# A change to a kernel

A Trainium2 kernel in raw Bass. Each change is traced through the code before it is run; then its result is given, and at the end why.

## The inputs

From the reference program:

~~~python
kernel_name = 'mk_conv_preact_d1_conv_nchw512_e91004'
_drawn_inputs = setup_inputs
def setup_inputs(seed: int = 0):
    np.random.seed(seed)
    _w = jnp.asarray
    def _rec_inputs():
        import jax
        import jax.numpy as jnp
        _gk = jax.random.key(seed)
        x = -7.109e-05 + 0.9999 * jax.random.normal(jax.random.fold_in(_gk, 1), (2, 512, 256, 256), jnp.float32)
        return x
    x = _rec_inputs()
    def _L0_conv_setup():
        import jax, jax.numpy as jnp
        import numpy as np
        B, C, H, W = (2, 512, 256, 256)
        EPS = 1e-05
        def _dwconv(x, k):
            return jax.lax.conv_general_dilated(x, k, window_strides=(1, 1), padding='VALID', dimension_numbers=('NCHW', 'OIHW', 'NCHW'), feature_group_count=x.shape[1])
        def _bn_relu(y, gamma, beta):
            m = jnp.mean(y, axis=(0, 2, 3), keepdims=True)
            v = jnp.var(y, axis=(0, 2, 3), keepdims=True)
            yn = (y - m) * jax.lax.rsqrt(v + EPS)
            return jax.nn.relu(yn * gamma.reshape(1, -1, 1, 1) + beta.reshape(1, -1, 1, 1))
        key = jax.random.key(seed)
        ks = jax.random.split(key, 11)
        inp = {'x': jax.random.normal(ks[0], (B, C, H, W), dtype=jnp.float32), 'w1': jax.random.normal(ks[1], (C, 1, H, 1), dtype=jnp.float32) * 0.05, 'w2': jax.random.normal(ks[2], (C, 1, 1, W), dtype=jnp.float32) * 0.05, 'g1': jax.random.uniform(ks[3], (C,), dtype=jnp.float32) + 0.5, 'b1': jax.random.normal(ks[4], (C,), dtype=jnp.float32) * 0.1, 'g2': jax.random.uniform(ks[5], (C,), dtype=jnp.float32) + 0.5, 'b2': jax.random.normal(ks[6], (C,), dtype=jnp.float32) * 0.1, 'lw1': jax.random.normal(ks[7], (2 * C, C), dtype=jnp.float32) * 0.02, 'lb1': jax.random.normal(ks[8], (2 * C,), dtype=jnp.float32) * 0.02, 'lw2': jax.random.normal(ks[9], (C, 2 * C), dtype=jnp.float32) * 0.02, 'lb2': jax.random.normal(ks[10], (C,), dtype=jnp.float32) * 0.02}
        return inp
    _L0_conv_all = _L0_conv_setup()
    _L0_conv_in = {k: v for k, v in _L0_conv_all.items() if k in ('w1', 'w2', 'g1', 'b1', 'g2', 'b2', 'lw1', 'lb1', 'lw2', 'lb2', )}
    del _L0_conv_all
    return {
        "x": x,
        "L0_conv_w1": _L0_conv_in["w1"],
        "L0_conv_w2": _L0_conv_in["w2"],
        "L0_conv_g1": _L0_conv_in["g1"],
        "L0_conv_b1": _L0_conv_in["b1"],
        "L0_conv_g2": _L0_conv_in["g2"],
        "L0_conv_b2": _L0_conv_in["b2"],
        "L0_conv_lw1": _L0_conv_in["lw1"],
        "L0_conv_lb1": _L0_conv_in["lb1"],
        "L0_conv_lw2": _L0_conv_in["lw2"],
        "L0_conv_lb2": _L0_conv_in["lb2"],
    }
def setup_inputs(seed=0):
    import zlib
    import numpy as np
    out = dict(_drawn_inputs(seed))
    spreads = {}
    factors = {'L0_conv_w1': 3.719,
     'L0_conv_w2': 181.262,
     'L0_conv_g1': 8.0,
     'L0_conv_b1': 17.115,
     'L0_conv_b2': 8.0,
     'L0_conv_lb1': 200.0,
     'L0_conv_lb2': 200.0,
     'L0_conv_g2': 8.0}
    for name, (base, spread) in spreads.items():
        noise = np.random.default_rng([zlib.crc32(name.encode()), seed]).standard_normal(out[name].shape)
        drawn = base * np.exp(spread * noise) if base else spread * noise
        out[name] = jnp.asarray(drawn.astype(out[name].dtype))
    for name, factor in factors.items():
        out[name] = (out[name] * factor).astype(out[name].dtype)
    return out
~~~

## The kernel

This version passes the check below. Parts that the changes do not touch are left out, as marked.

~~~python
import concourse.bass as bass
from concourse import mybir
from contextlib import ExitStack
P = 128
B, C, H, W = 2, 512, 256, 256
G = 32
CG = C // G
E = P // CG
JR = H // E
JH = JR // 2
UNITS = 2 * G
S = 9
HALF = JH * W
QG = 4
Q = G // QG
GB = P // CG
HID = 2 * C
HT = HID // P
CT = C // P
GROUP_N = CG * H * W
BN_N = B * W
EPS = 1e-5
POOL_ROWS = 3
DVE_ROWS = JH - POOL_ROWS
SET = 4
SETS = 4
LEFT = 32
FIRST = UNITS // 2
FG = G // 2
FQ = Q // 2
RING3 = 19
KEPT = 4
HELD = 5
REWORK = FIRST - KEPT
REWORK_AT = list(range(FIRST + 1, UNITS - 6)) + [UNITS - 5, UNITS - 3]
ACT_SCALES = G - 3
LAST_ORDER = list(range(UNITS - HELD, UNITS)) + list(range(UNITS - HELD))
def position(u, b):
    return 2 * u + b if u < FIRST else 4 * (u // 2) + 2 * b + u % 2
SEQUENCE = sorted(((u, b) for u in range(UNITS) for b in range(B)), key=lambda h: position(*h))
def filters_before(u, b):
    return u + 1 if u < FIRST else position(u, b) + 1 - FIRST
def slot_of(u, b):
    if u < RING3:
        return u % 3 + 4 * b
    if u < FIRST:
        return u % 4 + 4 * b
    if b == 0:
        return (4, 5, 0, 1)[u % 4]
    return {UNITS - 5: 2, UNITS - 2: 4, UNITS - 1: 5}.get(u, 6 + u % 2)
def rework_slot(r):
    return (8, 2, 3)[r % 3]
def last_slot(i):
    return (2, 6, 7, 4, 5, 3, 8, 0, 1)[i % S]
LOADS = [[] for _ in range(S)]
STORES = [[] for _ in range(S)]
for _u, _b in SEQUENCE[:2 * FIRST]:
    LOADS[slot_of(_u, _b)].append(("x", _u, _b))
for _u in range(FIRST - KEPT, FIRST):
    STORES[slot_of(_u, 0)].append(("x", _u, 0))
for _r in range(REWORK):
    LOADS[rework_slot(_r)].append(("re", _r))
    STORES[rework_slot(_r)].append(("re", _r))
for _u, _b in SEQUENCE[2 * FIRST:]:
    LOADS[slot_of(_u, _b)].append(("x", _u, _b))
    if _b == 0:
        STORES[slot_of(_u, 0)].append(("x", _u, 0))
for _i in range(UNITS):
    if _i >= HELD:
        LOADS[last_slot(_i)].append(("last", _i))
    STORES[last_slot(_i)].append(("last", _i))
def landed(slot, key):
    return 16 * (LOADS[slot].index(key) + 1)
def written(slot, key):
    return 16 * (STORES[slot].index(key) + 1)
def conv_preact(nc, x, w1, w2, g1, b1, g2, b2, w2_rows, lw1, lb1, lw2, lb2, out):
    f32 = mybir.dt.float32
    bf16 = mybir.dt.bfloat16
    ALU = mybir.AluOpType
    ACT = mybir.ActivationFunctionType
    AX = mybir.AxisListType
    x_v = x.rearrange("b (g c) (e j) w -> g (c e) b (j w)", c=CG, e=E)
    out_v = out.rearrange("b (g c) (e j) w -> g (c e) b (j w)", c=CG, e=E)
    with ExitStack() as ctx:
        def sb(name, shape, dt=f32):
            return ctx.enter_context(nc.sbuf_tensor(name, shape, dt))
        def pb(name):
            return ctx.enter_context(nc.psum_tensor(name, [P, 512], f32))
        def sem(name):
            return ctx.enter_context(nc.semaphore(name))
        xs = sb("xs", [P, S, HALF])
        lw1_sb = xs[:, 3].rearrange("p (t o k) -> p t o k", t=CT, o=HT)
        lw2_sb = xs[:, 7].rearrange("p (o c) -> p o c", o=HT)
        taps = sb("taps", [P, 2, JR, 2 * CG])
        w1_sb = sb("w1_sb", [P, G, JR])
        w2_c = sb("w2_c", [P, CT, W])
        w2_copy = sb("w2_copy", [P, 2, W])
        spread = sb("spread", [P, GB, P])
        prod = sb("prod", [P, B, POOL_ROWS, W])
        tree = sb("tree", [P, 2, B, POOL_ROWS, LEFT])
        mul_junk = sb("mul_junk", [P, 2, SET, W], mybir.dt.float8e5)
        sq_junk = sb("sq_junk", [P, HALF], mybir.dt.float8e5)
        mixed = sb("mixed", [P, CT, C])
        z = sb("z", [P, 2, B * W])
        w2_sb = z[:].rearrange("p i n -> p (i n)").rearrange("p (g j) -> p g j", g=G)
        prob = z[0:1, 0, :]
        own = sb("own", [P, CG])
        own2 = sb("own2", [P, 2, 2 * CG])
        fold4 = sb("fold4", [P, 32])
        sel = sb("sel", [P, 2, E, 2 * CG])
        ident = sb("ident", [P, P])
        sum_rows = sb("sum_rows", [P, 2, QG, CG])
        row_mask = sb("row_mask", [P, 2])
        share = sb("share", [P, 1])
        one = sb("one", [1, 1])
        minus_half = sb("minus_half", [P, QG * B + B])
        eps = sb("eps", [P, 2])
        same = sb("same", [P, P])
        block_mask = sb("block_mask", [P, GB])
        y2s = sb("y2s", [P, 2 * QG, B, JR])
        affine_in = sb("affine_in", [P, 4, G])
        affine = sb("affine", [P, 2, 2, Q])
        lb1_sb = sb("lb1_sb", [P, HT])
        bias = sb("bias", [1, C])
        tap_part = sb("tap_part", [P, 2, G])
        tap_sum = sb("tap_sum", [P, 2, 2, Q // 2])
        y_part = sb("y_part", [P, 2, B * W])
        y_sum = sb("y_sum", [P, G, B])
        sq_sum = sb("sq_sum", [P, 2, G, B])
        nmean, var = sb("nmean", [P, QG * B + B]), sb("var", [P, QG * B + B])
        rstd_a = sb("rstd_a", [P, FQ, QG * B + B])
        nmr_a = sb("nmr_a", [P, FQ, QG * B + B])
        rstd_b = sb("rstd_b", [P, FG, 2 * B])
        nmr_b = sb("nmr_b", [P, FG, 2 * B])
        off = sb("off", [P, 2, B])
        bn_st = sb("bn_st", [P, 2, 6])
        bn_mv = sb("bn_mv", [P, 2, 2])
        bn_var = sb("bn_var", [P, 2])
        bn_rstd = sb("bn_rstd", [P, 2])
        bn_a = sb("bn_a", [P, 2])
        bn_m = sb("bn_m", [P, 2])
        bn_b = sb("bn_b", [P, 2])
        dots = sb("dots", [P, Q, B])
        neg_max = sb("neg_max", [1, 1])
        exp_sum = sb("exp_sum", [1, 1])
        prob_m = sb("prob_m", [P, GB, CT])
        prob_g = sb("prob_g", [P, G])
        scale = sb("scale", [P, B, G])
        shift = sb("shift", [P, B, G])
        ps_w2 = [pb("ps_w2_0"), pb("ps_w2_1")]
        ps_part = [pb("ps_part0"), pb("ps_part1")]
        ps_y1 = pb("ps_y1")
        ps_y2 = pb("ps_y2")
# ... lines 154 to 167 left out
        w2_copied = sem("w2_copied")
        pe_read_x = sem("pe_read_x")
        rows_done = sem("rows_done")
        multiplied = sem("multiplied")
        added = sem("added")
# ... lines 173 to 183 left out
        off_ready, z_done = sem("off_ready"), sem("z_done")
        bn_ready, affine_ready, relu_done = sem("bn_ready"), sem("affine_ready"), sem("relu_done")
        dots_ready, logits_ready = sem("dots_ready"), sem("logits_ready")
        exp_asked, exp_done = sem("exp_asked"), sem("exp_done")
# ... lines 188 to 194 left out
        def bc(ap, n):
            return ap.unsqueeze(len(ap.shape)).to_broadcast(list(ap.shape) + [n])
        def stage(q, n):
            return 16 * q + n
        def batch_of(g, b):
            return g // QG if g < FG else FQ + 2 * (g - FG) + b
        def group_of(k):
            return (QG * k, None) if k < FQ else (FG + (k - FQ) // 2, (k - FQ) % 2)
        def quad_of(k):
            g, b = group_of(k)
            return g // QG if k < FQ or (b and g % QG == QG - 1) else None
        def width_of(k):
            return QG * B + B if k < FQ else 1 if quad_of(k) is None else 1 + B
        def part_of(u):
            return slice((u % 2) * HALF, (u % 2 + 1) * HALF)
        @block.sync
        def _(sp):
            def free_of_statistics(u, b):
                sp.wait_ge(rows_done, SETS * (position(u, b) + 1))
                sp.wait_ge(squared, position(u, b) + 1)
                if u < FIRST:
                    sp.wait_ge(multiplied, position(u, b) + 1)
                sp.wait_ge(pe_read_x, filters_before(u, b))
            def load(u, b):
# ... lines 219 to 223 left out
                elif n:
                    before = LOADS[s][n - 1]
                    if before in STORES[s]:
                        sp.wait_ge(x_stored[s], written(s, before))
                    else:
                        free_of_statistics(before[1], before[2])
                sp.dma_start(xs[:, s, :], x_v[u // 2, :, b, part_of(u)]).then_inc(x_loaded[s], 16)
            def load_again(r):
                s = rework_slot(r)
                n = LOADS[s].index(("re", r))
                if n:
                    before = LOADS[s][n - 1]
                    if before[0] == "x":
                        before = ("x", FIRST - KEPT + s, 0)
                    sp.wait_ge(x_stored[s], written(s, before))
                sp.dma_start(xs[:, s, :], x_v[r // 2, :, 0, part_of(r)]).then_inc(x_loaded[s], 16)
            sp.dma_start(w2_c[:], w2_rows.rearrange("(t p) w -> p t w", p=P)).then_inc(w2c_loaded, 16)
            load(0, 0)
# ... lines 242 to 254 left out
            sp.dma_start(lw2_sb, lw2.rearrange("(o p) c -> p o c", p=P)).then_inc(lw2_loaded, 16)
            for u in range(3, FIRST):
                for b in range(B):
                    load(u, b)
# ... lines 259 to 273 left out
            for i in range(HELD, UNITS):
# ... lines 275 to 278 left out
                sp.wait_ge(x_stored[s], written(s, before))
                sp.dma_start(xs[:, s, :], x_v[u // 2, :, 1, part_of(u)]).then_inc(x_loaded[s], 16)
            for s in range(S):
                sp.wait_ge(x_stored[s], 16 * len(STORES[s]))
        @block.gpsimd
        def _(pool):
            n = [0]
            def then_wait(ins):
                n[0] += 1
                ins.then_inc(pool_step, 1)
                pool.wait_ge(pool_step, n[0])
            def select(t, pattern, base, mult, op, fill):
                return nc.gpsimd.affine_select(out=t, in_=t, compare_op=op, fill=fill, base=base,
                                               pattern=pattern, channel_multiplier=mult)
# ... lines 293 to 299 left out
            def build(g):
                qp = g // QG % 2
                if g % QG < 2:
                    nc.gpsimd.tensor_copy(taps[:, g % 2, :, CG * (1 - qp):CG * (2 - qp)],
                                          own[:].unsqueeze(1).to_broadcast([P, JR, CG]))
                nc.gpsimd.tensor_tensor(
                    taps[:, g % 2, :, CG * qp:CG * (qp + 1)], own[:].unsqueeze(1).to_broadcast([P, JR, CG]),
                    bc(w1_sb[:, g, :], CG), ALU.mult).then_inc(taps_ready, 1)
            pool.wait_ge(w1_loaded, 16)
            build(0)
# ... lines 310 to 350 left out
            def group_factors(k):
# ... lines 352 to 358 left out
                def factors(cols):
                    then_wait(nc.gpsimd.tensor_tensor(r[:, cols], var[:, cols], minus_half[:, cols], ALU.pow))
                    return nc.gpsimd.tensor_tensor(m[:, cols], nmean[:, cols], r[:, cols], ALU.mult)
                if q is not None:
# ... lines 363 to 365 left out
                    nc.gpsimd.tensor_tensor(
                        off[:], m[:, width - B:width].unsqueeze(1).to_broadcast([P, 2, B]),
                        bc(tap_sum[:, q % 2, :, q // 2], B), ALU.mult).then_inc(off_ready, 1)
                    width -= B
                factors(slice(0, width)).then_inc(rstd_ready, 1)
            def channel_factors(q):
                pool.wait_ge(bn_ready, q + 1)
                then_wait(nc.gpsimd.tensor_tensor(bn_var[:], bn_mv[:, :, 1], eps[:], ALU.add))
                then_wait(nc.gpsimd.tensor_tensor(bn_rstd[:], bn_var[:], minus_half[:, 0:2], ALU.pow))
                if q:
                    pool.wait_ge(relu_done, 2 * q)
                then_wait(nc.gpsimd.tensor_tensor(bn_a[:], bn_rstd[:], affine[:, :, 0, q], ALU.mult))
                then_wait(nc.gpsimd.tensor_tensor(bn_m[:], bn_mv[:, :, 0], bn_a[:], ALU.mult))
                nc.gpsimd.tensor_tensor(bn_b[:], affine[:, :, 1, q], bn_m[:], ALU.subtract).then_inc(affine_ready, 1)
            def setup(u):
# ... lines 381 to 417 left out
            channel_factors(Q - 1)
        @block.tensor
        def _(pe):
            def spread_w2(g):
                if g >= 2:
                    pe.wait_ge(rows_done, SETS * 4 * (g - 1))
                    if g - 2 < FG:
                        pe.wait_ge(w2_copied, g - 1)
                nc.tensor.matmul(ps_w2[g % 2][:, 0:W], spread[:, g % GB, :], w2_c[:, g // GB, :],
                                 start=True, stop=True).then_inc(w2_ready, 1)
            def convolve(u):
                g, hf = u // 2, u % 2
# ... lines 430 to 434 left out
                for b in range(B):
                    pe.wait_ge(x_loaded[s[b]], landed(s[b], ("x", u, b)))
                for j in range(JH):
                    a = j % 4
                    last = nc.tensor.matmul(
                        ps_part[g % 2][32 * a:32 * a + 32, :], taps[:, g % 2, hf * JH + j, :],
                        xs[:, s[0]:s[1] + 1:s[1] - s[0], j * W:(j + 1) * W],
                        start=(hf == 0 and j < 4), stop=(hf == 1 and j >= JH - 4))
                last.then_inc(pe_read_x, 1)
            def convolve_half(u, b):
                g, hf, s = u // 2, u % 2, slot_of(u, b)
                if hf == 0:
                    if b == 0:
                        pe.wait_ge(taps_ready, g + 1)
                    pe.wait_ge(part_copied, 2 * g if g == FG else 2 * g - 1 + b)
                pe.wait_ge(x_loaded[s], landed(s, ("x", u, b)))
                for j in range(JH):
                    a = j % 4
                    last = nc.tensor.matmul(
                        ps_part[b][32 * a:32 * a + 32, 0:W], taps[:, g % 2, hf * JH + j, :],
                        xs[:, s, j * W:(j + 1) * W],
                        start=(hf == 0 and j < 4), stop=(hf == 1 and j >= JH - 4))
                last.then_inc(pe_read_x, 1)
            def fold_parts(g):
                q, a = g // QG, g % QG
                pe.wait_ge(part_copied, 2 * (g + 1))
                if a == 0 and q:
                    pe.wait_ge(z_done, 4 * q)
                    if q == FQ:
                        pe.wait_ge(prob_copied, 1)
                nc.tensor.matmul(ps_y1[32 * a:32 * a + 32, :], fold4[:], y_part[:, g % 2],
                                 start=True, stop=True).then_inc(folded, 1)
            def turn_rows(q):
                if q < FQ:
                    pe.wait_ge(y2_done, 2 * QG * (q + 1))
                else:
                    pe.wait_ge(rows_done, SETS * 4 * QG * (q + 1))
                if q:
                    pe.wait_ge(dots_ready, 2 * q)
                for e in range(E):
                    for a in range(QG):
                        last = nc.tensor.matmul(
                            ps_y2[32 * a:32 * a + 32, :].rearrange("p (b e j) -> p b e j", b=B, e=E)[:, :, e],
                            sel[:, q % 2, e, :], y2s[:, (QG * q + a) % (2 * QG)], start=True, stop=True)
                last.then_inc(y2_turned, 1)
            def moments(k):
                q, width = quad_of(k), width_of(k)
                g, b = group_of(k)
                if k < FQ:
                    gs, bs, end = slice(g, g + QG), slice(0, B), g + QG
                    pe.wait_ge(squared, 4 * end)
                    pe.wait_ge(part_copied, 2 * end)
                else:
                    gs, bs = slice(g, g + 1), slice(b, b + 1)
                    pe.wait_ge(squared, position(2 * g + 1, b) + 1)
                    pe.wait_ge(part_copied, 2 * g + b + 1)
                n = width if q is None else width - B
                if k:
                    pe.wait_ge(var_ready, k)
                if k == 0:
                    pe.wait_ge(masks_summed, 1)
                    pe.wait_ge(filter_copied, 1)
                    pe.wait_ge(lw1_copied, 2 * HT)
                if k == FQ:
                    pe.wait_ge(prob_taken, 1)
                d = (g // QG) % 2
                nc.tensor.matmul(ps_m[:, 0:n], row_mask[:, d:d + 1].to_broadcast([P, P]), y_sum[:, gs, bs],
                                 start=True, stop=True)
                for hf in range(2):
                    last = nc.tensor.matmul(ps_m[:, width:width + n], share[:].to_broadcast([P, P]),
                                            sq_sum[:, hf, gs, bs], start=(hf == 0), stop=(hf == 1))
                if q is not None:
                    for a in range(QG):
                        rows, ga = slice(32 * a, 32 * a + 32), QG * q + a
                        nc.tensor.matmul(ps_m[rows, n:width], row_mask[:, q % 2:q % 2 + 1].to_broadcast([P, 32]),
                                         y_sum[:, ga], start=True, stop=True)
                        for hf in range(2):
                            last = nc.tensor.matmul(ps_m[rows, width + n:2 * width], share[:].to_broadcast([P, 32]),
                                                    sq_sum[:, hf, ga], start=(hf == 0), stop=(hf == 1))
                last.then_inc(moments_ready, 1)
            def turn_lw1(o):
                if o:
                    pe.wait_ge(lw1_copied, 2 * o)
                for t in range(CT):
                    last = nc.tensor.transpose(ps_m[:, t * P:(t + 1) * P], lw1_sb[:, t, o, :], ident[:])
                last.then_inc(lw1_turned, 1)
            def mix(t, os):
                if t and os[0] == 0:
                    pe.wait_ge(mixed_copied, t)
                for o in os:
                    last = nc.tensor.matmul(
                        ps_l[:], lw1_sb[:, t, o, :], lw2_sb[:, o, :], start=(o == 0), stop=(o == HT - 1))
                if os[-1] == HT - 1:
                    last.then_inc(mixed_ready, 1)
            def biases():
                pe.wait_ge(mixed_copied, CT)
                pe.wait_ge(small_loaded, 16 * 6)
                for o in range(HT):
                    nc.tensor.matmul(ps_l[0:1, :], lb1_sb[:, o:o + 1], lw2_sb[:, o, :], start=(o == 0), stop=False)
                nc.tensor.matmul(ps_l[0:1, :], one[:], bias[:], start=False, stop=True).then_inc(bias_done, 1)
            def add_logits(q):
                row, h = q // FQ, q % FQ // 2
                if q % FQ == 0:
                    pe.wait_ge(bias_copied, 1)
                    if row:
                        pe.wait_ge(exp_done, row)
                    nc.tensor.matmul(ps_l[0:1, :], one[:], bias[:], start=True, stop=False)
                pe.wait_ge(dots_ready, 2 * (q + 1))
                for b in range(B):
                    last = nc.tensor.matmul(ps_l[0:1, :], dots[:, q, b:b + 1], mixed[:, B * h + b, :],
                                            start=False, stop=(q % FQ == FQ - 1 and b == B - 1))
                if q % FQ == FQ - 1:
                    last.then_inc(logits_ready, 1)
            def spread_prob(row):
                pe.wait_ge(prob_ready, row + 1)
                for t in range(CT):
                    last = nc.tensor.matmul(ps_y1[:, t:t + 1], prob[:, t * P:(t + 1) * P], exp_sum[:],
                                            start=True, stop=True)
                last.then_inc(prob_turned, 1)
                pe.wait_ge(prob_copied, row + 1)
                nc.tensor.matmul(ps_m[:, 0:G], same[:], prob_m[:].rearrange("p l t -> p (l t)"),
                                 start=True, stop=True).then_inc(prob_spread, 1)
            def finish_row(row):
                q = FQ * (row + 1) - 1
                fold_parts(QG * (q + 1) - 1)
                moments(batch_of(QG * (q + 1) - 1, 1))
                turn_rows(q)
                add_logits(q)
                spread_prob(row)
            pe.wait_ge(w2c_loaded, 16)
            pe.wait_ge(masks_built, 1)
            spread_w2(0)
            for u in range(FIRST):
                g, hf = u // 2, u % 2
                convolve(u)
                if hf == 0:
                    spread_w2(g + 1)
                if u == 1:
                    pe.wait_ge(masks_built, 2)
                    pe.wait_ge(taps_summed, 1)
                    sums = tap_part[:].rearrange("p i (h d a) -> p i h d a", d=2, a=QG)
                    for d in range(2):
                        for a in range(QG):
                            last = nc.tensor.matmul(ps_m[32 * a:32 * a + 32, 8 * d:8 * d + 8], own2[:, d],
                                                    sums[:, :, :, d, a], start=True, stop=True)
                    last.then_inc(filter_sums, 1)
                if 2 <= u <= 5:
                    if u == 2:
                        pe.wait_ge(lw1_loaded, 16)
                        pe.wait_ge(filter_copied, 1)
                    turn_lw1(2 * u - 4)
                    turn_lw1(2 * u - 3)
                if 6 <= u <= 13:
                    if u == 6:
                        pe.wait_ge(lw2_loaded, 16)
                        pe.wait_ge(lw1_copied, 2 * HT)
                    mix((u - 6) // 2, range(4 * ((u - 6) % 2), 4 * ((u - 6) % 2) + 4))
                if u == 14:
                    biases()
                if hf == 0 and g % QG == 3 and g >= 7:
                    add_logits(g // QG - 1)
                if hf == 0 and g % QG == 2:
                    fold_parts(g - 2)
                if hf and g:
                    if g % QG != 1:
                        fold_parts(g - 1)
                    if g % QG == 0:
                        turn_rows(g // QG - 1)
                        moments(batch_of(g - 1, 1))
            finish_row(0)
            for g in range(FG, G):
                for b in range(B):
                    for hf in range(2):
                        convolve_half(2 * g + hf, b)
                    if b == 0:
# ... lines 610 to 614 left out
                        if g % QG == 3 and g > FG + 3:
                            add_logits(g // QG - 1)
                    else:
                        if g % QG != 1 and g != FG:
                            fold_parts(g - 1)
# ... lines 620 to 625 left out
        def _(act):
            def square(u, b):
                s = slot_of(u, b)
                act.wait_ge(x_loaded[s], landed(s, ("x", u, b)))
                if u or b:
                    act.wait_ge(squared, position(u, b))
                nc.scalar.activation(sq_junk[:], xs[:, s, :], ACT.Square,
                                     accum_out=sq_sum[:, u % 2, u // 2, b:b + 1], saturate=False).then_inc(squared, 1)
            def copy_w2(g):
                act.wait_ge(w2_ready, g + 1)
                if g >= 2:
                    act.wait_ge(multiplied, 4 * (g - 1))
                nc.scalar.activation(w2_copy[:, g % 2], ps_w2[g % 2][:, 0:W], ACT.Identity
                                     ).then_inc(w2_copied, 1)
            def copy_parts(g):
                act.wait_ge(pe_read_x, 2 * (g + 1))
                if g >= 2:
                    act.wait_ge(folded, g - 1)
                for b in range(B):
                    nc.scalar.activation(y_part[:, g % 2, b * W:(b + 1) * W], ps_part[g % 2][:, b * W:(b + 1) * W],
                                         ACT.Identity, accum_out=y_sum[:, g, b:b + 1]).then_inc(part_copied, 1)
            def copy_part(g, b):
                act.wait_ge(pe_read_x, filters_before(2 * g + 1, b))
                if b == 0:
                    act.wait_ge(folded, g - 1)
                nc.scalar.activation(y_part[:, g % 2, b * W:(b + 1) * W], ps_part[b][:, 0:W],
                                     ACT.Identity, accum_out=y_sum[:, g, b:b + 1]).then_inc(part_copied, 1)
            def copy_lw1(o):
                act.wait_ge(lw1_turned, o + 1)
                for d in range(2):
                    nc.scalar.activation(
                        lw1_sb[:, :, o, :].rearrange("p t (a d c) -> p d t a c", d=2, a=QG)[:, d],
                        ps_m[:].rearrange("p (t d a c) -> p d t a c", t=CT, d=2, a=QG)[:, d], ACT.Identity
                    ).then_inc(lw1_copied, 1)
            def copy_mixed(t):
                act.wait_ge(mixed_ready, t + 1)
                nc.scalar.activation(mixed[:, t, :], ps_l[:], ACT.Identity).then_inc(mixed_copied, 1)
            def copy_bias():
                act.wait_ge(bias_done, 1)
                nc.scalar.activation(bias[:], ps_l[0:1, :], ACT.Identity).then_inc(bias_copied, 1)
            def normalise(q):
                r = rstd_a[:, q, QG * B:] if q < FQ else rstd_b[:, QG * (q + 1) - 1 - FG, B:2 * B]
                act.wait_ge(off_ready, q + 1)
                act.wait_ge(folded, QG * (q + 1))
# ... lines 670 to 678 left out
            def rectify(q):
                act.wait_ge(affine_ready, q + 1)
                for i, to in enumerate((z[:, 0], ps_y2[:])):
                    nc.scalar.activation(to, z[:, i], ACT.Relu, scale=bn_a[:, i:i + 1],
                                         bias=bn_b[:, i:i + 1]).then_inc(relu_done, 1)
            def exponential(row):
                act.wait_ge(exp_asked, row + 1)
                nc.scalar.activation(prob, ps_l[0:1, :], ACT.Exp, bias=neg_max[:], accum_out=exp_sum[:]
                                     ).then_inc(exp_done, 1)
            def scaled_by_act(s, g, done, count):
                nc.scalar.activation(xs[:, s, :], xs[:, s, :], ACT.Identity,
                                     scale=scale[:, 0, g:g + 1], bias=shift[:, 0, g:g + 1]).then_inc(done, 1)
                act.wait_ge(done, count)
            def store(u, b, s):
                act.dma_start(out_v[u // 2, :, b, part_of(u)], xs[:, s, :]).then_inc(x_stored[s], 16)
            def rework(r):
                s = rework_slot(r)
                act.wait_ge(x_loaded[s], landed(s, ("re", r)))
                scaled_by_act(s, r // 2, reworked, r + 1)
                store(r, 0, s)
            def store_first(g):
                act.wait_ge(scaled_first[0], 2 * (g - FG) + 1 if g < ACT_SCALES else ACT_SCALES - 2 * FG + g + 1)
                store(2 * g, 0, slot_of(2 * g, 0))
                if g < ACT_SCALES:
                    act.wait_ge(scaled_first[0], 2 * (g - FG) + 2)
                else:
                    act.wait_ge(group_coefs, g - FG + 1)
                    scaled_by_act(slot_of(2 * g + 1, 0), g, scaled_first[1], g - ACT_SCALES + 1)
                store(2 * g + 1, 0, slot_of(2 * g + 1, 0))
            copy_w2(0)
            for u in range(FIRST):
                for b in range(B):
                    square(u, b)
# ... lines 712 to 731 left out
            for i in range(1, KEPT, 2):
                u = FIRST - KEPT + i
                scaled_by_act(slot_of(u, 0), u // 2, scaled_kept[1], i // 2 + 1)
                store(u, 0, slot_of(u, 0))
            rework(0)
            for u, b in SEQUENCE[2 * FIRST:]:
                square(u, b)
                if u % 2:
# ... lines 740 to 747 left out
                    if position(u, b) == stage(q, 27):
                        rectify(q)
            normalise(Q - 1)
            rectify(Q - 1)
            exponential(1)
            for i, u in enumerate(LAST_ORDER):
                act.wait_ge(scaled_last, i + 1)
                store(u, 1, last_slot(i))
        @block.vector
        def _(dve):
            n = [0]
            def then_wait(ins):
                n[0] += 1
                ins.then_inc(dve_step, 1)
                dve.wait_ge(dve_step, n[0])
            def setup(h):
                if h == 1:
                    dve.wait_ge(w1_loaded, 16)
                    dve.wait_ge(w2_loaded, 16)
                    for i, w in enumerate((w1_sb[:], w2_sb)):
                        last = nc.vector.tensor_reduce(tap_part[:, i], w, AX.X, ALU.add)
                    last.then_inc(taps_summed, 1)
                if h == 3:
                    dve.wait_ge(filter_sums, 1)
                    nc.vector.tensor_copy(tap_sum[:].rearrange("p d i h -> p (d i h)"), ps_m[:, 0:2 * Q]
                                          ).then_inc(filter_copied, 1)
                if h == 6:
                    dve.wait_ge(masks_built, 3)
                    nc.vector.tensor_reduce(same[:], spread[:].rearrange("p l m -> p m l"), AX.X, ALU.add)
                    nc.vector.tensor_reduce(row_mask[:], sum_rows[:].rearrange("p d a c -> p d (a c)"), AX.X, ALU.add)
                    nc.vector.tensor_reduce(
                        affine[:].rearrange("p i k q -> p (i k q)"),
                        affine_in[:].rearrange("p i (q a) -> p (i q) a", a=QG), AX.X, ALU.add
                    ).then_inc(masks_summed, 1)
            sets = [0]
            def multiply_rows(u, b):
                g, s = u // 2, slot_of(u, b)
                dve.wait_ge(x_loaded[s], landed(s, ("x", u, b)))
                if u % 2 == 0 and b == 0:
                    if g < FG:
                        dve.wait_ge(w2_copied, g + 1)
                    else:
                        dve.wait_ge(w2_ready, g + 1)
                    if g % QG == 0 and g >= 2 * QG:
                        dve.wait_ge(y2_turned, g // QG - 1)
                rows = DVE_ROWS if u < FIRST else JH
                for first in range(0, rows, SET):
                    if sets[0] >= 2:
                        dve.wait_ge(rows_done, sets[0] - 1)
                    for j in range(first, min(first + SET, rows)):
                        row = (u % 2) * JH + j
                        last = nc.vector.scalar_tensor_tensor(
                            out=mul_junk[:, sets[0] % 2, j - first, :], in0=xs[:, s, j * W:(j + 1) * W], scalar=1.0, saturate=False,
                            in1=ps_w2[g % 2][:, 0:W], op0=ALU.mult, op1=ALU.mult,
                            accum_out=y2s[:, g % (2 * QG), b, row:row + 1])
                    last.then_inc(rows_done, 1)
                    sets[0] += 1
            def finish_rows(u):
                first = (u % 2) * JH + DVE_ROWS
                dve.wait_ge(tree_done, 2 * (u + 1))
                nc.vector.tensor_reduce(y2s[:, u // 2 % (2 * QG), :, first:first + POOL_ROWS], tree[:, u % 2],
                                        AX.X, ALU.add).then_inc(y2_done, 1)
            def group_moments(k):
                width = width_of(k)
                dve.wait_ge(moments_ready, k + 1)
                if k:
                    dve.wait_ge(rstd_ready, k)
                then_wait(nc.vector.tensor_scalar(nmean[:, 0:width], ps_m[:, 0:width], -1.0, None, ALU.mult))
                then_wait(nc.vector.scalar_tensor_tensor(
                    out=var[:, 0:width], in0=ps_m[:, 0:width], scalar=1.0, in1=nmean[:, 0:width],
                    op0=ALU.mult, op1=ALU.mult))
                then_wait(nc.vector.tensor_tensor(ps_m[:, 64:64 + width], ps_m[:, width:2 * width], var[:, 0:width],
                                                  ALU.add))
                nc.vector.tensor_scalar(var[:, 0:width], ps_m[:, 64:64 + width], 0.0, EPS, ALU.max, ALU.add
                                        ).then_inc(var_ready, 1)
            def channel_moments(q):
                if q:
                    dve.wait_ge(affine_ready, q)
                for i in range(2):
                    dve.wait_ge(z_done, 4 * q + 2 * (i + 1))
                    last = nc.vector.bn_stats(bn_st[:, i], z[:, i])
                then_wait(last)
                for i in range(2):
                    last = nc.vector.bn_aggr(bn_mv[:, i], bn_st[:, i])
                last.then_inc(bn_ready, 1)
            def dot_products(q):
                dve.wait_ge(relu_done, 2 * (q + 1))
                for b in range(B):
                    nc.vector.scalar_tensor_tensor(
                        out=z[:, 1, b * W:(b + 1) * W], in0=z[:, 0, b * W:(b + 1) * W], scalar=1.0,
                        in1=ps_y2[:, b * W:(b + 1) * W], op0=ALU.mult, op1=ALU.mult,
                        accum_out=dots[:, q, b:b + 1]).then_inc(dots_ready, 1)
            def softmax(row):
                dve.wait_ge(logits_ready, row + 1)
                nc.vector.reduce_max(neg_max[:], ps_l[0:1, :], AX.X, negate=True).then_inc(exp_asked, 1)
                dve.wait_ge(exp_done, row + 1)
                nc.vector.reciprocal(exp_sum[:], exp_sum[:]).then_inc(prob_ready, 1)
                dve.wait_ge(prob_turned, row + 1)
                nc.vector.tensor_tensor(prob_m[:], ps_y1[:, 0:CT].unsqueeze(1).to_broadcast([P, GB, CT]),
                                        bc(block_mask[:], CT), ALU.mult).then_inc(prob_copied, 1)
                dve.wait_ge(prob_spread, row + 1)
            p_of_group = ps_m[:, 0:G].rearrange("p (l t) -> p t l", t=CT)
            def coefficients_first_half(row):
                p_a = p_of_group[:, 0:CT // 2].rearrange("p t (q a) -> p t q a", a=QG)
                views = [t[:, row, 0:FG].rearrange("p (t q a) -> p t q a", t=CT // 2, a=QG) for t in (scale, shift)]
                facts = [t[:, :, row:QG * B:B].rearrange("p (t q) a -> p t q a", t=CT // 2) for t in (rstd_a, nmr_a)]
                for t in range(CT // 2):
                    nc.vector.tensor_tensor(views[0][:, t], facts[0][:, t], p_a[:, t], ALU.mult)
                    last = nc.vector.tensor_tensor(views[1][:, t], facts[1][:, t], p_a[:, t], ALU.mult)
                return last
            def coefficients_second_half(row):
                views = [t[:, row, FG:].rearrange("p (t l) -> p t l", l=GB) for t in (scale, shift)]
                facts = [t[:, :, row].rearrange("p (t l) -> p t l", l=GB) for t in (rstd_b, nmr_b)]
                nc.vector.tensor_tensor(views[0], facts[0], p_of_group[:, CT // 2:], ALU.mult)
                return nc.vector.tensor_tensor(views[1], facts[1], p_of_group[:, CT // 2:], ALU.mult)
            def scaled_by_dve(s, b, g):
                return nc.vector.tensor_scalar(xs[:, s, :], xs[:, s, :], scale[:, b, g:g + 1], shift[:, b, g:g + 1],
                                               ALU.mult, ALU.add)
            def coefficients_of_group(g):
                dve.wait_ge(rstd_ready, batch_of(g, 0) + 1)
                k = g - FG
                nc.vector.tensor_scalar(scale[:, 0, g:g + 1], rstd_b[:, k, 0:1], prob_g[:, g:g + 1], 1.0,
                                        ALU.mult, ALU.add)
                nc.vector.tensor_scalar(shift[:, 0, g:g + 1], nmr_b[:, k, 0:1], prob_g[:, g:g + 1], None,
                                        ALU.mult).then_inc(group_coefs, 1)
                dve.wait_ge(group_coefs, k + 1)
            def scale_first(u):
                scaled_by_dve(slot_of(u, 0), 0, u // 2).then_inc(scaled_first[0], 1)
            for u in range(FIRST):
                for b in range(B):
                    multiply_rows(u, b)
# ... lines 879 to 881 left out
                    for q in range(FQ - 1):
# ... lines 883 to 886 left out
                        if 2 * u + b == stage(q, 28):
                            dot_products(q)
            finish_rows(FIRST - 1)
            group_moments(FQ - 1)
            channel_moments(FQ - 1)
            dot_products(FQ - 1)
            softmax(0)
            then_wait(coefficients_first_half(0))
            nc.vector.tensor_scalar(scale[:, 0, 0:FG], scale[:, 0, 0:FG], 1.0, None, ALU.add).then_inc(coefs_ready, 1)
            nc.vector.tensor_copy(prob_g[:].rearrange("p (t l) -> p t l", l=GB), p_of_group).then_inc(prob_taken, 1)
            dve.wait_ge(coefs_ready, 1)
            for i in range(0, KEPT, 2):
                u = FIRST - KEPT + i
                scaled_by_dve(slot_of(u, 0), 0, u // 2).then_inc(scaled_kept[0], 1)
            dve.wait_ge(prob_taken, 1)
            for u, b in SEQUENCE[2 * FIRST:]:
                g = u // 2
                multiply_rows(u, b)
# ... lines 905 to 922 left out
            then_wait(coefficients_second_half(1))
            then_wait(nc.vector.tensor_scalar(scale[:, 1], scale[:, 1], 1.0, None, ALU.add))
            for i, u in enumerate(LAST_ORDER):
                s = last_slot(i)
                if i >= HELD:
                    dve.wait_ge(x_loaded[s], landed(s, ("last", i)))
                scaled_by_dve(s, 1, u // 2).then_inc(scaled_last, 1)
def kernel(**inputs):
    import numpy as np
    import concourse.bacc as bacc
    from concourse.bass_utils import run_bass_kernel_spmd
    a = {k.replace("L0_conv_", ""): np.asarray(v) for k, v in inputs.items()}
    def by_partition(w):
        return w.reshape(G, CG, E, -1).transpose(1, 2, 0, 3).reshape(P, G, -1)
    laid = {
        "x": a["x"],
# ... lines 939 to 944 left out
    }
    nc = bacc.Bacc("TRN2", target_bir_lowering=False, num_devices=1)
    arrays, args = {}, []
    for name, v in laid.items():
        arrays[f"in_{name}"] = np.ascontiguousarray(v)
        args.append(nc.dram_tensor(f"in_{name}", v.shape, mybir.dt.from_np(v.dtype), kind="ExternalInput").ap())
    out = nc.dram_tensor("out_0", (B, C, H, W), mybir.dt.float32, kind="ExternalOutput").ap()
    conv_preact(nc, *args, out)
    r = run_bass_kernel_spmd(nc, [arrays], core_ids=[0])
    return r.results[0]["out_0"]
~~~

## The check

Each version is built for the chip and then run in the instruction-level simulator with its race detector on. The run must end, and the outputs must be finite and agree with the reference within bounds. A version can fail by a data race, a semaphore race, a deadlock, NaN or inf, wrong values, a read of memory that it has not written, or a refusal by the build. The simulator fills memory that was never written with NaN and refuses most reads of bytes that still belong to an earlier tile.

## Change 1, to the kernel above

~~~diff
--- before.py
+++ after.py
@@ -98,7 +98,7 @@
         spread = sb("spread", [P, GB, P])
         prod = sb("prod", [P, B, POOL_ROWS, W])
         tree = sb("tree", [P, 2, B, POOL_ROWS, LEFT])
-        mul_junk = sb("mul_junk", [P, 2, SET, W], mybir.dt.float8e5)
+        mul_junk = sb("mul_junk", [P, SET, W], bf16)
         sq_junk = sb("sq_junk", [P, HALF], mybir.dt.float8e5)
         mixed = sb("mixed", [P, CT, C])
         z = sb("z", [P, 2, B * W])
@@ -554,12 +554,18 @@
                 pe.wait_ge(prob_copied, row + 1)
                 nc.tensor.matmul(ps_m[:, 0:G], same[:], prob_m[:].rearrange("p l t -> p (l t)"),
                                  start=True, stop=True).then_inc(prob_spread, 1)
+            def keep_warm(n):
+                for _ in range(n):
+                    nc.tensor.matmul(ps_part[0][:], same[:], mixed[:, 0, :], start=True, stop=True)
             def finish_row(row):
                 q = FQ * (row + 1) - 1
                 fold_parts(QG * (q + 1) - 1)
                 moments(batch_of(QG * (q + 1) - 1, 1))
                 turn_rows(q)
+                pe.wait_ge(bn_ready, q + 1)
+                keep_warm(3)
                 add_logits(q)
+                keep_warm(2)
                 spread_prob(row)
             pe.wait_ge(w2c_loaded, 16)
             pe.wait_ge(masks_built, 1)
@@ -790,14 +796,26 @@
                         dve.wait_ge(w2_ready, g + 1)
                     if g % QG == 0 and g >= 2 * QG:
                         dve.wait_ge(y2_turned, g // QG - 1)
-                rows = DVE_ROWS if u < FIRST else JH
+                if u >= FIRST:
+                    with dve.Fori(0, SETS) as i:
+                        dve.wait_ge(rows_done, i + sets[0])
+                        for j in range(SET):
+                            row = (u % 2) * JH + j
+                            last = nc.vector.scalar_tensor_tensor(
+                                out=mul_junk[:, j, :], in0=xs[:, s, bass.ds(j * W + i * (SET * W), W)], scalar=1.0,
+                                in1=ps_w2[g % 2][:, 0:W], op0=ALU.mult, op1=ALU.mult,
+                                accum_out=y2s[:, g % (2 * QG), b, bass.ds(row + i * SET, 1)])
+                        last.then_inc(rows_done, 1)
+                    sets[0] += SETS
+                    return
+                rows = DVE_ROWS
                 for first in range(0, rows, SET):
-                    if sets[0] >= 2:
-                        dve.wait_ge(rows_done, sets[0] - 1)
+                    if sets[0]:
+                        dve.wait_ge(rows_done, sets[0])
                     for j in range(first, min(first + SET, rows)):
                         row = (u % 2) * JH + j
                         last = nc.vector.scalar_tensor_tensor(
-                            out=mul_junk[:, sets[0] % 2, j - first, :], in0=xs[:, s, j * W:(j + 1) * W], scalar=1.0, saturate=False,
+                            out=mul_junk[:, j - first, :], in0=xs[:, s, j * W:(j + 1) * W], scalar=1.0,
                             in1=ps_w2[g % 2][:, 0:W], op0=ALU.mult, op1=ALU.mult,
                             accum_out=y2s[:, g % (2 * QG), b, row:row + 1])
                     last.then_inc(rows_done, 1)
~~~

### Trace

1. The hunks, in order.
 - `mul_junk` goes from `[P, 2, SET, W]` float8e5 to `[P, SET, W]` bf16.
 - `keep_warm(n)` is new: PE matmuls into `ps_part[0]`, reading `same` and `mixed[:, 0, :]`. `finish_row` gains `pe.wait_ge(bn_ready, q + 1)`, `keep_warm(3)` and `keep_warm(2)`.
 - `multiply_rows` for `u >= FIRST` becomes a run-time loop of `SETS` trips with register offsets into `xs` and `y2s`, and a register wait on `rows_done`.
 - For `u < FIRST` the wait becomes `rows_done >= sets[0]`, the junk loses its parity index, and `saturate=False` goes.

2. Space and dtype of `mul_junk`. Before: 2*4*256*1 = 2048 bytes per partition. After: 4*256*2 = 2048 bytes. The total does not move. Can the product leave bf16's range? Float8e5 could overflow, which the old `saturate=False` concerned. `w2` has scale 0.05*181.262, about 9, and `x` about 1, so products stay in the tens or hundreds. `accum_out` goes to `y2s`, an f32 tensor, so the sum does not pass through bf16, and nothing in print reads `mul_junk`.

3. Set counts. E = 128/16 = 8, JR = 32, JH = 16, SETS = 4, DVE_ROWS = 13. For `u < FIRST`, `range(0, 13, 4)` gives 0, 4, 8, 12: four sets, the last with one row. For `u >= FIRST` the loop makes four trips and then `sets[0] += SETS`. Each half still counts 4, so `SETS * (position(u, b) + 1)` in `free_of_statistics` and `SETS * 4 * (g - 1)` in `spread_w2` still match.

4. Single junk buffer: can set n overwrite set n-1 while that is unfinished?
 - First trips: `sets[0]` = 0 has no wait. `sets[0]` = 1 waits `rows_done >= 1`, raised by the last instruction of set 0. `sets[0]` = 2 waits for 2.
 - The Trainium skill states that VectorE's queue is strict FIFO, and the increment sits on the last engine instruction, so it fires on that instruction's completion.
 - Inside one set the rows use distinct `j - first`. The one-row set at first = 12 writes only row 0, after all of the previous set.
 The stricter wait closes the write-after-write that dropping the parity index could have opened.

5. Can the stricter wait hang? Its value equals the increments that earlier DVE instructions in the same stream will make, with none from another engine. At the first loop, `sets[0]` = 32*2*4 = 256. Trip i = 0 waits for 256, reached when the final first-half set completes; i = 1 waits for 257, raised by trip 0; i = 3 waits for 259. The next half starts at 260. The last half starts at 508, waits for 508 to 511, and ends with 512. A wait never exceeds what is already issued. `last.then_inc(rows_done, 1)` is inside the `with` body, so it runs on every trip.

6. Register offsets. `j * W + i * (SET * W)`: i = 0, j = 0 gives 0; i = 1, j = 2 gives 512 + 1024 = 1536, row 6; i = 3, j = 3 gives 768 + 3072 = 3840, and 3840 + 256 = 4096 = HALF. The `y2s` column is `(u % 2) * 16 + j + 4i`: for odd u it ends at 16 + 3 + 12 = 31, below JR = 32. Row and column name the same j + 4i, so each sum lands where the unrolled form put it. The first dim remains the 128 partitions. The bf16 `mul_junk` slice is static, and `y2s` is f32 with an element-aligned step. `in0` is in SBUF and `in1` in PSUM, so the two-SBUF-input quadrant hazard does not arise. Slot `s`, `g` and `b` are Python constants for each call.

7. Do the guards before the rows survive the early `return`? The `x_loaded` wait, `w2_ready` wait and `y2_turned` wait stand above the new branch, so all still run before the loop. The `return` skips only the static loop. `dve_step` counting in `then_wait` is untouched, as the loop body has no `then_wait`. Whether `Fori` accepts a register expression in `wait_ge` is not refuted by any line; the Bass description says such expressions are lowered to register operations.

8. `keep_warm` operands. `same` is `[P, 128]` f32, `mixed[:, 0, :]` is `[P, 512]` f32, the output 512 f32, exactly one bank of 2 KiB. Who wrote them?
 - `same` is written in `setup(6)` before `masks_summed`. PE waits on `masks_summed` in `moments(0)`, well before `finish_row`.
 - `mixed` is written by `copy_mixed`, and PE waits `mixed_copied >= CT` in `biases()` at u == 14.
 Both reads are ordered and on written bytes.

9. Is `ps_part[0]` free at `finish_row(0)`? Its last user is group 14, and group 15 uses `ps_part[1]`. ScalarE reads them in `copy_parts`. `fold_parts(15)` runs first in `finish_row` and waits `part_copied >= 32`, which covers all 16 groups with two copies each. So no ScalarE access can collide in that bank. At `finish_row(1)`, `fold_parts(31)` waits for 64, the last copy of all.

10. After row 0's warm matmuls, `convolve_half(32, 0)` writes `ps_part[0][..., 0:W]` on the same PE. The Trainium skill says matmuls start and complete in program order. Its j < 4 matmuls use `start=True` in quadrants a = 0..3, which clears the bits left by `keep_warm` and overwrites. The stale columns 256..511 are not read: `copy_part` reads `[:, 0:W]`. That read waits on `pe_read_x`, raised after all those matmuls.

11. Does `keep_warm` harm the open accumulation in `ps_l`? `add_logits` for q = 3 continues with `start=False`. Per the Trainium skill, `start`'s clear covers only the bank of the output, and `ps_l`, `ps_m` and `ps_y1` are separate one-bank tensors. The dots and prob data are untouched.

12. New wait `bn_ready >= q + 1`. Row 0: value 4, raised by `channel_moments(3)`, which needs `z_done` from `normalise(3)`. Its PE inputs, folding, moments and turned rows, are all issued before the wait. `add_logits` next waits `dots_ready >= 8`, which follows `affine_ready` and hence `bn_ready` = 4. So the wait adds no dependence beyond the following one. Row 1 takes value 8, and its `dots_ready >= 16` likewise depends on `channel_factors(7)`, which waits `bn_ready >= 8`. No cycle arises.

13. Weighing: counts, offsets, junk reuse, bank reuse and waits close. The riskiest new access is the warm write to `ps_part[0]`, closed by `pe.wait_ge(part_copied, 2 * (g + 1))` in `fold_parts`. What remains is builder acceptance of the register-driven loop, against which no line speaks. The forecast is that the version passes.

Verdict before the run: it passes the check (chance of passing: 86 in 100).

### Result

The version passed the check.

## Why change 1 passed

A near version failed with a data race:

~~~text
RaceCondition: Single-core race (core 0)
WRITE(mul_junk) without proper synchronization with prior op WRITE(mul_junk) which is DVE instruction #1, but this WRITE is only synchronized with DVE instructions through #0.
Prior Instruction I-5419 : DVE TensorScalarPtr wait:S[w2_copied]>=1 out=[dt.float8e5@mul_junk_set:[[2048, 128], [1, 256]], dt.float32@y2s_set:[[512, 128], [1, 1]]] in=[dt.float32@xs_set:[[36864, 128], [1, 256]], 1, dt.float32@ps_w2_0_set:[[512, 128], [1, 256]]] op0=AluOpType.mult reverse0=False op1=AluOpType.mult reverse1=False apply_transpose=False is_tensor_scalar_addr=False is_scalar_tensor_tensor=True is_tensor_tensor_scan=False negate_second_output=False 
[cut]
~~~

From that version to this one (the hunks that bear on the fault; 2 others are left out):

~~~diff
--- before.py
+++ after.py
@@ -99,5 +99,5 @@
         prod = sb("prod", [P, B, POOL_ROWS, W])
         tree = sb("tree", [P, 2, B, POOL_ROWS, LEFT])
-        mul_junk = sb("mul_junk", [P, 2, SET, W], mybir.dt.float8e5)
+        mul_junk = sb("mul_junk", [P, SET, W], bf16)
         sq_junk = sb("sq_junk", [P, HALF], mybir.dt.float8e5)
         mixed = sb("mixed", [P, CT, C])
@@ -791,12 +797,24 @@
                     if g % QG == 0 and g >= 2 * QG:
                         dve.wait_ge(y2_turned, g // QG - 1)
-                rows = DVE_ROWS if u < FIRST else JH
+                if u >= FIRST:
+                    with dve.Fori(0, SETS) as i:
+                        dve.wait_ge(rows_done, i + sets[0])
+                        for j in range(SET):
+                            row = (u % 2) * JH + j
+                            last = nc.vector.scalar_tensor_tensor(
+                                out=mul_junk[:, j, :], in0=xs[:, s, bass.ds(j * W + i * (SET * W), W)], scalar=1.0,
+                                in1=ps_w2[g % 2][:, 0:W], op0=ALU.mult, op1=ALU.mult,
+                                accum_out=y2s[:, g % (2 * QG), b, bass.ds(row + i * SET, 1)])
+                        last.then_inc(rows_done, 1)
+                    sets[0] += SETS
+                    return
+                rows = DVE_ROWS
                 for first in range(0, rows, SET):
-                    if False:
-                        dve.wait_ge(rows_done, sets[0] - 1)
+                    if sets[0]:
+                        dve.wait_ge(rows_done, sets[0])
                     for j in range(first, min(first + SET, rows)):
                         row = (u % 2) * JH + j
                         last = nc.vector.scalar_tensor_tensor(
-                            out=mul_junk[:, sets[0] % 2, j - first, :], in0=xs[:, s, j * W:(j + 1) * W], scalar=1.0, saturate=False,
+                            out=mul_junk[:, j - first, :], in0=xs[:, s, j * W:(j + 1) * W], scalar=1.0,
                             in1=ps_w2[g % 2][:, 0:W], op0=ALU.mult, op1=ALU.mult,
                             accum_out=y2s[:, g % (2 * QG), b, row:row + 1])
~~~

`mul_junk` is now a single buffer, so each set of four rows overwrites the bytes of the set just before it. For `u < FIRST`, `if sets[0]: dve.wait_ge(rows_done, sets[0])` holds set n until all n earlier sets have raised `rows_done`. For `u >= FIRST`, `dve.wait_ge(rows_done, i + sets[0])` does the same on each trip. It waits for 256 to 259 in the first looped half and 508 to 511 in the last. The increment sits on a set's last instruction, and rows inside a set differ by `j`.

In the near version the wait stood under `if False:`. Its buffer had two halves, chosen by `sets[0] % 2`, so set 2 came back to set 0's bytes with no wait. The message reports WRITE(mul_junk) against WRITE(mul_junk), both on DVE, "only synchronized with DVE instructions through #0". The prior one, I-5419 with `wait:S[w2_copied]>=1`, is likely the first row of set 0, and the later one likely row 0 of set 2; the message does not name it.

The deciding rule comes from the message: DVE issue order alone does not order two writes to the same bytes; a semaphore wait or an explicit drain must. The kernel before the change met it with `rows_done >= sets[0] - 1` and two halves. One buffer needs the stricter `sets[0]`.

The trace in hindsight. The forecast was right. Step 4 decided it: it matched the loss of the parity index with the stricter wait, and step 5 recounted the values (256 first, 511 last wait, 512 at the end). Step 4 leans partly on strict FIFO, but the near version's message shows that the checker needs the semaphore, which the same step also names. Step 2's product range is an estimate. Step 11 treats `ps_l` and `ps_m` as one-bank tensors although their declarations are left out, and step 12 takes `z_done` from `normalise`, which is partly left out. The pass settles step 7's doubt about the register wait in `Fori`, and the simulator's acceptance of the register offsets and the warm matmuls. It settles nothing about the chip.

To carry over. When a scratch buffer goes from two halves to one, check that the reuse wait tightens by one set, from `sets[0] - 1` to `sets[0]`, and that a run-time loop repeats that wait and its increment on every trip. This holds even for a junk output written by DVE alone and never read.
